# A change to a kernel

A Trainium2 kernel in Tile for eight cores. Each change is traced through the code before it is run; then its result is given, and at the end why.

## The inputs

From the reference program:

~~~python
kernel_name = 'mk_prb_d1_jaxref_r4_7d77a6'
~~~

The reference program's inputs, by name, type and shape, before any split over the cores:

~~~text
L0_attn_queries: bfloat16 [4, 1024, 256]
L0_attn_Wq: bfloat16 [256, 1024]
L0_attn_Wkv: bfloat16 [256, 2048]
L0_attn_Wout: bfloat16 [1024, 256]
L0_attn_bout: bfloat16 [256]
L0_ffn_w_gate: bfloat16 [704, 256]
L0_ffn_w_up: bfloat16 [704, 256]
L0_ffn_w_down: bfloat16 [256, 704]
~~~

## The kernel

This version passes the check below. Parts that the changes do not touch are left out, as marked.

~~~python
import numpy as np
from concourse import bass, mybir
from concourse.libnrt import (
    PhysicalAddress,
    get_dma_mask_from_physical,
    logical_to_physical_core_id,
)
from concourse.masks import make_identity
BF = mybir.dt.bfloat16
F32 = mybir.dt.float32
ALU = mybir.AluOpType
ACT = mybir.ActivationFunctionType
AX = mybir.AxisListType
ENG = mybir.EngineType
NTOK = 1024
HALF = 512
NP = 4
NKT = 8
RN22 = float(2.0**22)
SIXTH = float((1.0 + 2.0**-21) / 6.0)
GUARD_MID = float(127 << 23)
GUARD_DEV = float(96 << 23)
T0 = 16.9
ORDER = (
    117, 118, 110, 1, 6, 132, 112, 97, 4, 10, 17, 46, 125, 43, 2, 33, 12, 61, 45, 25, 26, 27, 28, 47, 135, 126,
    21, 22, 23, 24, 122, 19, 7, 9, 0, 5, 87, 3, 44, 111, 73, 15, 119, 8, 18, 14, 35, 36, 37, 38, 39, 40, 41, 42,
    29, 76, 11, 13, 98, 89, 16, 140, 141, 75, 85, 78, 50, 51, 52, 53, 31, 20, 91, 34, 48, 49, 32, 99, 65, 66, 67,
    68, 62, 60, 116, 104, 113, 54, 55, 56, 57, 64, 30, 100, 101, 102, 103, 138, 139, 114, 115, 120, 121, 133, 134,
    58, 63, 106, 107, 108, 109, 129, 80, 59, 79, 74, 130, 131, 69, 70, 71, 72, 86, 92, 123, 124, 77, 81, 82, 83,
    84, 105, 93, 94, 95, 96, 127, 128, 136, 137, 88, 90
)
DUE = (
    ((0, 1, 4, 5, 6, 7), -43.5),
    ((20, 21, 22, 25, 26, 27), -4.5),
    ((46, 47, 48), 11.5),
    ((55, 56, 57, 60, 61, 62), 1.0),
    ((63, 64, 65, 66, 67, 68, 71), -30.0),
    ((73, 74, 75, 76, 77, 78, 79, 80, 83), -0.5),
    ((98, 99, 100), -4.5),
    ((104, 105, 106, 109, 110, 111), -53.5),
    ((132, 133, 134, 135, 136, 137, 140), 56.5),
    ((143, 144, 145), -20.0),
    ((148, 149, 150), -12.5),
    ((151, 152, 153, 154, 155, 156, 157, 158, 161), 15.0),
    ((180, 181, 182, 183, 184, 185, 188), 3.5),
    ((193, 194, 195), 117.5),
    ((213, 214, 215, 216, 217, 218, 221), 74.0),
    ((224, 225, 226), -40.5),
    ((241, 242, 243, 244, 245, 246, 249), -25.0),
    ((252, 253, 254), -29.0),
    ((312,), 87.0),
)
ON = (
)
def input_shard_spec():
    return {
        "L0_attn_queries": (("core_a", "core_b"), None, None),
        "L0_ffn_w_gate": (("core_a", "core_b", "hbm"), None),
        "L0_ffn_w_up": (("core_a", "core_b", "hbm"), None),
        "L0_ffn_w_down": (("core_a", "core_b", "hbm"), None),
    }
def _rope_tables():
    inv = 1.0 / 10000.0 ** (np.arange(0, 32, 2, dtype=np.float32) / np.float32(32))
    ang = np.arange(NTOK, dtype=np.float32)[:, None] * inv[None, :].astype(np.float32)
    cos, sin = np.cos(ang).astype(np.float32), np.sin(ang).astype(np.float32)
    c = np.ones((64, NTOK), np.float32)
    s = np.zeros((64, NTOK), np.float32)
    c[0:32:2], c[1:32:2] = cos.T, cos.T
    s[0:32:2], s[1:32:2] = -sin.T, sin.T
    tab = np.stack([np.concatenate([c, c]), np.concatenate([s, s])], axis=1)
    return tab
class Op:
    def __init__(self, eng, cost, fn, deps=(), bg=None, lat=0.2, ring=None):
        self.eng, self.cost, self.fn, self.deps, self.bg, self.lat, self.ring = eng, cost, fn, list(deps), bg, lat, ring
        self.costs = eng if isinstance(eng, dict) else {"DVE": cost, "ACT": cost - 0.1} if eng == "any" else {eng: cost}
        self.end = None
        self.after = []
        self.readers = []
class Planner:
    def __init__(self, t0, rings):
        self.t = {e: t0 for e in ("PE", "DVE", "ACT", "Pool", "SP")}
        self.rings = {k: [[] for _ in range(n)] for k, n in rings.items()}
        self.fill, self.smm, self.pend = [], [], []
    def add(self, *a, **k):
        op = Op(*a, **k)
        (self.smm if op.ring == "s" else self.fill if op.eng == "PE" else self.pend).append(op)
        return op
    def ready(self, op, eng):
        t = self.t[eng]
        for d in op.deps:
            if d.end is None:
                return None
            t = max(t, d.end + (d.lat if d.eng_used != eng or eng != "PE" else 0))
        if op.ring:
            for d in self.rings[op.ring][0]:
                if d.end is None:
                    return None
                t = max(t, d.end + 0.1)
        if any(d.end is None for d in op.after):
            return None
        return t
    def emit(self, op, eng, start):
        if op.ring:
            r = self.rings[op.ring]
            r.pop(0)
            r.append(op.readers)
        op.eng_used = eng
        op.end = start + op.costs[eng]
        self.t[eng] = op.end
        op.fn(eng)
    def pick(self, eng):
        best = None
        bgs = None
        for op in self.pend:
# ... lines 115 to 119 left out
            if len(op.costs) > 1:
                t += 0.25 if eng == "ACT" else op.costs[eng] - min(op.costs.values())
            if op.bg is None:
                if best is None or t < best[0]:
                    best = (t, op)
            else:
                key = (max(t, self.t[eng] + 0.05), op.bg)
                if bgs is None or key < bgs[0]:
                    bgs = (key, op, t)
# ... lines 129 to 131 left out
    def pick_pe(self):
        c = None
        for i, op in enumerate(self.fill[: self.window]):
            t = self.ready(op, "PE")
            if t is not None and (c is None or t + self.skip * i < c[2]):
                c = (t, op, t + self.skip * i)
        if self.smm:
            t = self.ready(self.smm[0], "PE")
            if t is not None and (c is None or t <= c[0] + self.s_bias):
                return t, self.smm[0]
        return c and c[:2]
    def run(self):
        while self.fill or self.smm or self.pend:
            c = []
            p = self.pick_pe()
            if p:
                c.append((p[0], 1, "PE", p[1]))
            for i, e in enumerate(("DVE", "ACT", "Pool", "SP")):
                p = self.pick(e)
                if p:
                    c.append((p[0], 2 + i, e, p[1]))
            t, _, eng, op = min(c, key=lambda x: x[:2])
            if self.smm and op is self.smm[0]:
                self.smm.remove(op)
                self.emit(op, eng, t + (0 if self.last_s else 0.2))
                self.last_s = True
            else:
                (self.fill if eng == "PE" else self.pend).remove(op)
                if eng == "PE":
                    self.last_s = False
                self.emit(op, eng, t)
def kernel(tc, ins, outs):
# ... lines 164 to 175 left out
    with ExitStack() as es:
# ... lines 177 to 182 left out
        dram = es.enter_context(tc.tile_pool(name="dram", bufs=1, space=bass.MemoryType.DRAM))
        psS = es.enter_context(tc.psum_pool(name="psS", bufs=3))
        psM = es.enter_context(tc.psum_pool(name="psM", bufs=2))
        xt = const.tile([128, 8, 256], BF, name="xt")
        wq = const.tile([128, 2, 512], BF, name="wq")
        wk = const.tile([128, 2, 512], BF, name="wk")
        wv = const.tile([128, 2, 512], BF, name="wv")
        tab = const.tile([128, 2, NTOK], BF, name="tab")
        wf = const.tile([128, 3, 176], BF, name="wf")
        bo = const.tile([128, 256], BF, name="bo")
        wo = const.tile([128, 2, 4, 256], BF, name="wo")
        def load_x(eng, t, n, sel):
            eng.dma_start(
                out=xt[:, t : t + n, :],
                in_=x_in[0, bass.ds(sel * HALF + (t % 4) * 128, n * 128), :].rearrange("(t p) d -> p t d", p=128),
            )
        wcols = lambda w, o: w[:, bass.ds(hh * 512 + o, 512)].rearrange("(c p) n -> p c n", p=128)
        with tc.manual_schedule(engines={ENG.SP, ENG.Activation}):
            eps = const.tile([128, 1], F32, name="eps")
            nc.vector.memset(eps[:], 1e-5)
            zeros = const.tile([128, 512], BF, name="zeros")
# ... lines 204 to 206 left out
            warm = const.tile([128, 1], F32, name="warm")
# ... lines 208 to 213 left out
            nc.sync.dma_start(out=tab[:, :, 512:1024], in_=table[:, :, bass.ds(hh * HALF, HALF)])
            for i, w in enumerate((wg_in, wu_in, wd_in)):
                nc.sync.dma_start(out=wf[:, i, :], in_=w[:, :].flatten().rearrange("(p f) -> p f", p=128))
            nc.sync.dma_start(out=bo[:], in_=bo_in[None, :].broadcast_to((128, 256)))
            nc.sync.dma_start(out=wo[:, 0], in_=wo_in[bass.ds(hh * 512, 512), :].rearrange("(c p) n -> p c n", p=128))
            nc.sync.dma_start(out=wo[:, 1], in_=wo_in[bass.ds(oth * 512, 512), :].rearrange("(c p) n -> p c n", p=128))
        ident = const.tile([128, 128], BF, name="ident")
        make_identity(nc, ident[:])
        V = const.tile([128, NKT, 8, 65], BF, name="V")
        nc.gpsimd.memset(V[:, :, :, 64:65], 1.0)
        ones = const.tile([128, 1], BF, name="ones")
        nc.gpsimd.memset(ones[:], 1.0)
        fin = [const.tile([128, w], BF, name=f"fin{b}") for b, w in enumerate((512, 256, 260))]
        every = [const.tile([128, 8, w], BF, name=f"every{b}") for b, w in enumerate((512, 256))]
        last = [const.tile([64, 8, 260], BF, name=f"last{i}") for i in range(2)]
        nc.gpsimd.memset(fin[2][:, 256:260], 0.0)
        wqs = const.tile([128, 2, 128], BF, name="wqs")
        wks = const.tile([128, 2, 128], BF, name="wks")
        def swap_cols(eng, dst, src):
            a, b_ = (t.rearrange("p c (n two) -> p c n two", two=2) for t in (src, dst))
            for j in range(2):
                eng.tensor_copy(out=b_[:, :, :, j], in_=a[:, :, :, 1 - j])
        swap_cols(nc.gpsimd, wks[:], wk[:, :, 0:128])
        swap_cols(nc.gpsimd, wqs[:], wq[:, :, 0:128])
        mv = const.tile([128, 8, 2], F32, name="mv")
        rstd = const.tile([128, 8], F32, name="rstd")
        nb = const.tile([128, 8], F32, name="nb")
        xn = const.tile([128, 8, 256], BF, name="xn")
        xnT = const.tile([128, 2, NTOK], BF, name="xnT")
        def ln_stats(ts):
            sts = []
            for t in ts:
                sts.append(small.tile([128, 6], F32, name=f"st{t % 4}"))
                nc.vector.bn_stats(out=sts[-1][:], in_=xt[:, t, :])
            for t, st in zip(ts, sts):
                nc.vector.bn_aggr(out=mv[:, t, :], in_=st[:])
        def ln_rstd(b, neg):
            bs = slice(b * 4, b * 4 + 4)
            sd = small.tile([128, 4], F32, name="sd")
            nc.scalar.activation(out=sd[:], in_=mv[:, bs, 1], func=ACT.Sqrt, bias=eps[:])
            nc.vector.reciprocal(out=rstd[:, bs], in_=sd[:])
            if neg:
                nc.vector.scalar_tensor_tensor(out=nb[:, bs], in0=mv[:, bs, 0], scalar=-1.0, in1=rstd[:, bs], op0=ALU.mult, op1=ALU.mult)
        def ln_xn(t, eng):
            if eng is nc.scalar:
                nc.scalar.activation(out=xn[:, t, :], in_=xt[:, t, :], func=ACT.Identity, scale=rstd[:, t : t + 1], bias=nb[:, t : t + 1])
            else:
                eng.tensor_scalar(
                    out=xn[:, t, :], in0=xt[:, t, :], scalar1=mv[:, t, 0:1], scalar2=rstd[:, t : t + 1],
                    op0=ALU.subtract, op1=ALU.mult,
                )
        def job_xT(tp, act):
            ps = psM.tile([128, 2, 2, 128], BF, name="m", tag="m")
            for i in range(2):
                for c in range(2):
                    nc.tensor.transpose(out=ps[:, c, i, :], in_=xn[:, tp * 2 + i, c * 128 : c * 128 + 128], identity=ident[:])
            (nc.scalar.copy if act else nc.vector.tensor_copy)(
                out=xnT[:, :, tp * 256 : tp * 256 + 256], in_=ps[:].rearrange("p c i q -> p c (i q)")
            )
        pl = Planner(T0, {"m": 2, "s": 3})
        pl.window, pl.s_bias, pl.skip, pl.last_s = 57, -0.05, 0.01, False
        add = pl.add
        E = {"DVE": nc.vector, "ACT": nc.scalar, "Pool": nc.gpsimd, "SP": nc.sync}
        def copy(eng, out, in_):
            (nc.scalar.copy if eng == "ACT" else nc.vector.tensor_copy)(out=out, in_=in_)
        def mtile(shape, dt):
            return psM.tile(shape, dt, name="m", tag="m")
        QT = const.tile([128, NP, NTOK], BF, name="QT")
        KT = const.tile([128, NP, NTOK], BF, name="KT")
        done = {}
        def proj(ps, w, sl):
            for c in range(2):
                nc.tensor.matmul(ps, lhsT=w[:, c, :], rhs=xnT[:, c, sl], start=c == 0, stop=c == 1)
        def qk0(name, w, ws, dst, qb, deps):
            sl = slice(qb * 512, qb * 512 + 512)
            d = {}
            def mm(i, m):
                def f(_):
                    d["ps", i] = mtile([128, 512], F32)
                    proj(d["ps", i][:], m, sl)
                return f
            def t1(_):
                d["t1"] = rope.tile([128, 512], BF, name="t1")
                nc.vector.tensor_tensor(out=d["t1"][:], in0=d["ps", 0][:], in1=tab[:, 0, sl], op=ALU.mult)
            def ev(eng):
                d["t2"] = rope.tile([128, 512], BF, name="t2")
                copy(eng, d["t2"][:], d["ps", 1][:])
            def t2(_):
                nc.vector.tensor_tensor(out=d["t2"][:], in0=d["t2"][:], in1=tab[:, 1, sl], op=ALU.mult)
            def ad(_):
                nc.vector.tensor_tensor(out=dst[:, 0, sl], in0=d["t1"][:], in1=d["t2"][:], op=ALU.add)
            a = add("PE", 0.5, mm(0, w[:, :, 0:128]), deps, ring="m")
            b_ = add("PE", 0.5, mm(1, ws), deps, ring="m")
            o1 = add("DVE", 0.6, t1, [a])
            o2 = add("ACT", 0.48, ev, [b_])
            a.readers, b_.readers = [o1], [o2]
            o3 = add("DVE", 0.34, t2, [o2])
            done[name, 0, qb] = add("DVE", 0.34, ad, [o1, o3])
        def qk(name, w, dst, p, qb, due):
            sl = slice(qb * 512, qb * 512 + 512)
            d = {}
            def mm(_):
                d["ps"] = mtile([128, 512], F32)
                proj(d["ps"][:], w[:, :, p * 128 : p * 128 + 128], sl)
            def ev(eng):
                d["raw"] = rope.tile([128, 512], BF, name="raw")
                copy(eng, d["raw"][:], d["ps"][:])
            def sw(_):
                d["sw"] = rope.tile([128, 512], BF, name="sw")
                r2, s2 = (t[:].rearrange("(n two) f -> n two f", two=2) for t in (d["raw"], d["sw"]))
                for j in range(2):
                    nc.sync.dma_start(out=s2[:, j, :], in_=r2[:, 1 - j, :])
            def t1(eng):
                E[eng].tensor_tensor(out=dst[:, p, sl], in0=d["raw"][:], in1=tab[:, 0, sl], op=ALU.mult)
            def t2(eng):
                E[eng].tensor_tensor(out=d["sw"][:], in0=d["sw"][:], in1=tab[:, 1, sl], op=ALU.mult)
            def ad(eng):
                E[eng].tensor_tensor(out=dst[:, p, sl], in0=dst[:, p, sl], in1=d["sw"][:], op=ALU.add)
            a = add("PE", 0.5, mm, [xTop[2 * qb], xTop[2 * qb + 1]], ring="m")
            e = add("any", 0.58, ev, [a] + ringdep("rope"))
            a.readers = [e]
            dm = add("SP", 0.8, sw, [e], lat=2.3)
            o1 = add({"DVE": 0.34, "Pool": 1.11}, 0, t1, [e], bg=due)
            o2 = add({"DVE": 0.34, "Pool": 1.11}, 0, t2, [dm], bg=due)
            o3 = add({"DVE": 0.34, "Pool": 1.11}, 0, ad, [o1, o2], bg=due)
            used("rope", [o3])
            done[name, p, qb] = o3
        rings = {"rope": [[]] * 4}
        def ringdep(k):
            return list(rings[k][0])
        def used(k, ops):
            rings[k] = rings[k][1:] + [ops]
        def v(kt):
            d = {}
            def mm(_):
                d["ps"] = mtile([128, 512], F32)
                for c in range(2):
                    nc.tensor.matmul(d["ps"][:], lhsT=xnT[:, c, kt * 128 : kt * 128 + 128], rhs=wv[:, c, :], start=c == 0, stop=c == 1)
            def ev(eng):
                copy(eng, V[:, kt, :, 0:64], d["ps"][:].rearrange("p (h d) -> p h d", d=64))
            a = add("PE", 0.5, mm, [xTop[kt // 2]], ring="m")
            a.readers = [add("any", 0.58, ev, [a])]
            done["V", kt] = a.readers[0]
        def xT(tp):
            d = {}
            def mm(_):
                d["ps"] = mtile([128, 2, 2, 128], BF)
                for i in range(2):
                    for c in range(2):
                        nc.tensor.transpose(out=d["ps"][:, c, i, :], in_=xn[:, tp * 2 + i, c * 128 : c * 128 + 128], identity=ident[:])
            def ev(eng):
                copy(eng, xnT[:, :, tp * 256 : tp * 256 + 256], d["ps"][:].rearrange("p c i q -> p c (i q)"))
            a = add("PE", 0.3, mm, [xnop[tp * 2], xnop[tp * 2 + 1]], ring="m")
            xTop[tp] = add("any", 0.4, ev, [a])
            a.readers = [xTop[tp]]
        def quant(src, dst, n, deps, due):
            nb_ = n // 16
            P = 128
            d = {}
            blk = lambda a: a.rearrange("p (b k) -> p b k", k=16)
            rsb = lambda t: t[:].unsqueeze(2).broadcast_to((P, nb_, 16))
            def f1(_):
                d["am"] = small.tile([P, nb_], F32, name="q_am")
                nc.vector.tensor_reduce(out=d["am"][:], in_=blk(src()), axis=AX.X, op=ALU.max, apply_absolute_value=True)
            def f2(_):
                d["sc"] = small.tile([P, nb_], F32, name="q_sc")
                nc.vector.tensor_scalar(out=d["sc"][:], in0=d["am"][:], scalar1=SIXTH, scalar2=1e-12, op0=ALU.mult, op1=ALU.max)
            def f3(_):
                d["rs"] = small.tile([P, nb_], F32, name="q_rs")
                nc.vector.reciprocal(out=d["rs"][:], in_=d["sc"][:])
            def f4(eng):
                d["v"] = ffn.tile([P, n], F32, name="q_v")
                E[eng].tensor_tensor(out=blk(d["v"][:]), in0=blk(src()), in1=rsb(d["rs"]), op=ALU.mult)
            def f5(eng):
                d["c"] = ffn.tile([P, n], F32, name="q_c")
                if eng == "ACT":
                    nc.scalar.activation(out=d["c"][:], in_=d["v"][:], func=ACT.Abs)
                    return
                nc.vector.tensor_scalar(
                    out=d["c"][:].bitcast(mybir.dt.int32), in0=d["v"][:].bitcast(mybir.dt.int32), scalar1=0x7FFFFFFF,
                    scalar2=None, op0=ALU.bitwise_and,
                )
            def f6(_):
                nc.vector.tensor_scalar(out=d["c"][:], in0=d["c"][:], scalar1=1.0, scalar2=RN22, op0=ALU.max, op1=ALU.mult)
            def f7(_):
                nc.gpsimd.tensor_tensor(out=d["v"][:], in0=d["v"][:], in1=d["c"][:], op=ALU.add)
            def f8(_):
                nc.gpsimd.tensor_tensor(out=d["v"][:], in0=d["v"][:], in1=d["c"][:], op=ALU.subtract)
            def f9(eng):
                E[eng].tensor_tensor(out=blk(dst()), in0=blk(d["v"][:]), in1=rsb(d["sc"]), op=ALU.mult)
            m = n / 1000.0
            o = add("DVE", 0.05 + 1.08 * m, f1, deps, bg=due)
            o = add("DVE", 0.09, f2, [o], bg=due)
            o = add("DVE", 0.05 + 0.43 * m, f3, [o], bg=due)
            dp = {"DVE": 0.05 + 1.08 * m, "Pool": 2.4 * m}
            o = add(dp, 0, f4, [o] + ringdep("q"), bg=due)
            o = add("DVE", 0.05 + 0.57 * m, f5, [o], bg=due)
            o = add("DVE", 0.05 + 0.57 * m, f6, [o], bg=due)
            o = add("Pool", 2.4 * m, f7, [o])
            o = add("Pool", 2.4 * m, f8, [o])
            o = add(dp, 0, f9, [o], bg=due)
            used("q", [o])
            return o
        rings["q"] = [[]] * 2
        wqd = const.tile([128, 528], BF, name="wqd")
        wdr = dram.tile([3, 22528], BF, name="wdr")
        wrow = const.tile([88, 2, 256], BF, name="wrow")
        wdrow = const.tile([32, 768], BF, name="wdrow")
        nc.gpsimd.memset(wdrow[:, 704:768], 0.0)
        wmine = const.tile([128, 544], BF, name="wmine")
        wall = const.tile([128, 8, 544], BF, name="wall")
        def ffn_weights(deps, due):
            o = quant(lambda: wf[:].rearrange("p a b -> p (a b)"), lambda: wqd[:], 528, deps, due)
            d = {}
            def bounce(_):
                nc.sync.dma_start(out=wdr[:, :].rearrange("a (p f) -> p a f", p=128), in_=wqd[:].rearrange("p (a f) -> p a f", a=3))
                nc.sync.dma_start(out=wrow[:], in_=wdr[0:2, :].rearrange("a (p f) -> p a f", p=88))
                nc.sync.dma_start(out=wdrow[:, 0:704], in_=wdr[2, :].rearrange("(p f) -> p f", p=32))
            def mm(_):
                ps = d["ps"] = mtile([128, 1024], BF)
                for i in range(2):
                    for c in range(2):
                        o_ = (i * 2 + c) * 88
                        nc.tensor.transpose(out=ps[:, o_ : o_ + 88], in_=wrow[:, i, c * 128 : c * 128 + 128], identity=ident[0:88, 0:88])
                for c in range(6):
                    o_ = 352 + c * 32
                    nc.tensor.transpose(out=ps[:, o_ : o_ + 32], in_=wdrow[:, c * 128 : c * 128 + 128], identity=ident[0:32, 0:32])
            def ev(eng):
                copy(eng, wmine[:], d["ps"][:, 0:544])
            def send(_):
                with tc.collective(replica_groups=groups, shared_outs=[wall[:]], sems=1) as cc:
                    (recv,) = cc.sems
                    inc = cc.remote_dma_broadcast_einops(wall[:], wmine[:], remote_sem=recv, repeat="R p f -> S p R f")
                    cc.wait_inc(recv, inc, acquire=[wall[:]])
            o = add("SP", 0.3, bounce, [o], lat=5.5)
            done["wrow"] = o
            def finish():
                a = add("PE", 0.5, mm, [done["wrow"]], ring="m")
                e = add("any", 0.5, ev, [a])
                a.readers = [e]
                done["wall"] = add("Pool", 0.3, send, [e], lat=5.0)
            return finish
        blocks = [(p, o, n) for o, n in ((0, 512), (512, 256), (768, 128), (896, 128)) for p in range(NP)]
        OTX = const.tile([128, NP * 512 + 32], BF, name="OTX")
        ORX = const.tile([128, NP * 512 + 32], BF, name="ORX")
        split = lambda t: t[:, 0 : NP * 512].rearrange("p (a q) -> p a q", a=NP)
        RC = [const.tile([128, 32], F32, name=f"RC{q}") for q in range(2)]
        nc.gpsimd.memset(RC[1][:], 1.0)
        OT = [split(OTX), const.tile([128, NP, 512], BF, name="OT1")]
        OR = split(ORX)
        PT, On, pvop, exps = {}, {}, {}, {"all": []}
        pt_tile, pt_blocks = {}, {}
        for i, (p, _, n) in enumerate(blocks):
            j, u0 = ((i, 0), (4 + p // 2, p % 2 * 4), (6, p * 2), (7, p * 2))[i // 4]
            PT[i] = (j, u0)
            pt_blocks.setdefault(j, []).append(i)
        def pt(i):
            j, u0 = PT[i]
            return pt_tile[j][:, u0:8]
        def scores(i):
# ... lines 474 to 476 left out
            for u in range(NKT // per):
                d = {}
                def mm(_, u=u, d=d):
                    s = d["s"] = psS.tile([128, 2, 512], F32, name="s")
                    for j in range(per):
                        kt = u * per + j
                        for h in range(2):
                            r = slice(h * 64, h * 64 + 64)
                            nc.tensor.matmul(
                                s[:, h, j * nq : j * nq + nq], lhsT=KT[r, p, kt * 128 : kt * 128 + 128], rhs=QT[r, p, q0 : q0 + nq],
                                start=True, stop=True, tile_position=(h * 64, 0),
                            )
                def ex(_, u=u, d=d):
                    if PT[i][0] not in pt_tile:
                        pt_tile[PT[i][0]] = ptp.tile([128, NKT, 2, 512], BF, name="PT")
                    nc.scalar.activation(out=pt(i)[:, u], in_=d["s"][:], func=ACT.Exp, scale=0.125)
# ... lines 493 to 500 left out
        def pv_mm(ps, i, h, qt, kt, start, stop):
            p, q0, nq = blocks[i]
            per = 512 // nq
            o = (kt % per) * nq + qt * 128
            nc.tensor.matmul(ps, lhsT=pt(i)[:, kt // per, h, o : o + 128], rhs=V[:, kt, 2 * p + h, :], start=start, stop=stop)
        def pv(i):
# ... lines 507 to 514 left out
            for heads in banks:
# ... lines 516 to 518 left out
                def mm(_, g=0, d=d, groups_=groups_, heads=heads, nh=nh):
                    if g == 0:
                        d["ps"] = mtile([128, nh, n, 65], F32)
                    h, qt = groups_[g]
                    for kt in range(NKT):
                        pv_mm(d["ps"][:, h - heads[0], qt, :], i, h, qt, kt, kt == 0, kt == NKT - 1)
                def nrm(_, d=d, heads=heads, nh=nh):
                    ps = d["ps"]
                    if blk not in On:
                        On[blk] = small.tile([128, 4, 128], BF, name="On")
                    rec = RC[qb][:].rearrange("p (a h t) -> p a h t", a=NP, h=2)[:, p, heads[0] : heads[0] + nh, o : o + n]
                    nc.vector.reciprocal(out=rec, in_=ps[:, :, :, 64])
                    nc.vector.tensor_tensor(
                        out=On[blk][:, 0:n, heads[0] * 64 : heads[0] * 64 + nh * 64].rearrange("p t (h d) -> p h t d", h=nh),
                        in0=ps[:, :, :, 0:64], in1=rec.unsqueeze(3).broadcast_to((128, nh, n, 64)), op=ALU.mult,
                    )
                first = None
                for g in range(ng):
                    f = lambda e_, g=g, mm=mm: mm(e_, g)
                    deps = ([exps[i, u] for u in range(8 * nq // 512)] + [done["V", kt] for kt in range(NKT)]) if g == 0 else [last]
                    last = add("PE", 0.3, f, deps, ring="m" if g == 0 else None)
                    first = first or last
                    pvop[i].append(last)
                nop = add("DVE", 0.37 + 0.045 * ng, nrm, [last])
                first.readers = [nop]
                nops.append(nop)
            d2 = {}
            def tr(_):
                d2["ps"] = mtile([128, 512], BF)
                for qt in range(n):
                    nc.tensor.transpose(out=d2["ps"][:, qt * 128 : qt * 128 + 128], in_=On[blk][:, qt, :], identity=ident[:])
            def ev(eng):
                copy(eng, OT[qb][:, p, q0 % 512 : q0 % 512 + nq], d2["ps"][:, 0:nq])
            def finish():
                a = add("PE", 0.07 * n, tr, nops, ring="m")
                e = add("any", 0.1 + 0.07 * n, ev, [a])
                a.readers = [e]
                done["OT", i] = e
            return finish
        def exchange():
            def cp(_):
                nc.vector.tensor_copy(out=OTX[:, NP * 512 :], in_=RC[0][:])
            def send(_):
                with tc.collective(replica_groups=groups, shared_outs=[ORX[:]], sems=2) as cc:
                    recv, passed = cc.sems
                    met = cc.remote_sem_update_broadcast(passed).ins
                    for arm in tc.SwitchCoreId([ENG.Pool], n=512):
                        rank = arm.logical % 8
                        lp = arm.logical - rank + (rank ^ 1)
                        pd = logical_to_physical_core_id(lp, arm.node_id_4, trn_type="TRN2")
                        mask = get_dma_mask_from_physical(arm.pa.phys, pd)
                        pa = PhysicalAddress.from_phys(pd)
                        cc.remote_dma_fused([
                            bass.RemoteDMATransfer(
                                dma_engine_mask=mask, srcs=[OTX[:]],
                                dsts=[bass.Dst(ORX[:], rid=pa.rid, pnc=pa.pnc, write_sem=recv.sem)],
                                alu_op=bass.HOSTGEN_ALU_COPY,
                            )
                        ])
                    cc.wait_inc(recv, 16, acquire=[ORX[:]])
                    cc.wait_inc(passed, met.remote_sem_inc(), acquire=[ORX[:]])
            o = add("DVE", 0.1, cp, [done["OT", 3]])
            done["OR"] = add("Pool", 0.3, send, [o], lat=5.0)
        xq = const.tile([128, 4, 256], BF, name="xq")
        xqT = const.tile([128, 2, 512], BF, name="xqT")
        acc = const.tile([128, 4, 256], F32, name="acc")
        hq = [const.tile([128, 768], BF, name=f"hq{t}") for t in range(2)]
        for t in range(2):
            nc.gpsimd.memset(hq[t][:, 704:768], 0.0)
        hT = const.tile([128, 2, 6, 128], BF, name="hT")
        def xquant(tp, due):
            d = {}
            def f(i):
                def g(eng):
                    if i == 0:
                        d["x"] = ffn.tile([128, 2, 256], F32, name="xnf")
                    t = 4 + tp * 2 + i
                    if eng == "ACT":
                        nc.scalar.activation(out=d["x"][:, i, :], in_=xt[:, t, :], func=ACT.Identity, scale=rstd[:, t : t + 1], bias=nb[:, t : t + 1])
                        return
                    nc.vector.tensor_scalar(
                        out=d["x"][:, i, :], in0=xt[:, t, :], scalar1=mv[:, t, 0:1], scalar2=rstd[:, t : t + 1],
                        op0=ALU.subtract, op1=ALU.mult,
                    )
                return g
            def ac(i):
                def g(_):
                    t = tp * 2 + i
                    nc.gpsimd.tensor_tensor(out=acc[:, t, :], in0=xt[:, 4 + t, :], in1=bo[:], op=ALU.add)
                return g
            a0 = add("DVE", 0.33, f(0), [done["K", 0, 1]], bg=due)
            a1 = add("DVE", 0.33, f(1), [a0], bg=due)
            o = quant(lambda: d["x"][:].rearrange("p t d -> p (t d)"),
                      lambda: xq[:, tp * 2 : tp * 2 + 2, :].rearrange("p t d -> p (t d)"), 512, [a1], due)
            for i in range(2):
                done["acc0", tp * 2 + i] = add("Pool", 0.63, ac(i), [o])
            d2 = {}
            def mm(_):
                d2["ps"] = mtile([128, 2, 2, 128], BF)
                for i in range(2):
                    for c in range(2):
                        nc.tensor.transpose(out=d2["ps"][:, c, i, :], in_=xq[:, tp * 2 + i, c * 128 : c * 128 + 128], identity=ident[:])
            def ev(eng):
                copy(eng, xqT[:, :, tp * 256 : tp * 256 + 256], d2["ps"][:].rearrange("p c i q -> p c (i q)"))
            def finish():
                a = add("PE", 0.3, mm, [o], ring="m")
                a.readers = [add("any", 0.4, ev, [a])]
                done["xqT", tp] = a.readers[0]
            return finish
        hf = {}
        def gu(t, j):
            d = {}
            def mm(name, off):
                def f(_):
                    ps = d[name] = mtile([128, 352], F32)
                    for c in range(2):
                        nc.tensor.matmul(
                            ps[:], lhsT=xqT[:, c, t * 128 : t * 128 + 128],
                            rhs=wall[:, j * 4 : j * 4 + 4, off + c * 88 : off + c * 88 + 88], start=c == 0, stop=c == 1,
                        )
                return f
            def th(_):
                d["th"] = ffn.tile([128, 352], F32, name="th")
                nc.scalar.activation(out=d["th"][:], in_=d["g"][:], func=ACT.Tanh, scale=0.5)
            def ha(_):
                d["ha"] = ffn.tile([128, 352], F32, name="ha")
                nc.vector.scalar_tensor_tensor(out=d["ha"][:], in0=d["th"][:], scalar=1.0, in1=d["g"][:], op0=ALU.add, op1=ALU.mult)
            def hm(_):
                if t not in hf:
                    hf[t] = ffn.tile([128, 704], F32, name="hf")
                nc.vector.scalar_tensor_tensor(
                    out=hf[t][:, j * 352 : j * 352 + 352], in0=d["ha"][:], scalar=0.5, in1=d["u"][:], op0=ALU.mult, op1=ALU.mult
                )
# ... lines 652 to 658 left out
        rings["hf"] = [[]] * 2
        def hquant(t, due):
            done["hq", t] = quant(lambda: hf[t][:], lambda: hq[t % 2][:, 0:704], 704,
                                  [done["hf", t, 0], done["hf", t, 1]] + ([done["hT", t - 2]] if t >= 2 else []), due)
            used("hf", [done["hq", t]])
        def htr(t):
            d = {}
            def mm(_):
                d["ps"] = mtile([128, 6, 128], BF)
                for c in range(6):
                    nc.tensor.transpose(out=d["ps"][:, c, :], in_=hq[t % 2][:, c * 128 : c * 128 + 128], identity=ident[:])
            def ev(eng):
                copy(eng, hT[:, t % 2], d["ps"][:])
            a = add("PE", 0.45, mm, [done["hq", t]] + ([done["down", t - 2]] if t >= 2 else []), ring="m")
            a.readers = [add("any", 0.55, ev, [a])]
            done["hT", t] = a.readers[0]
        def down(t):
            d = {}
            def mm(_):
                ps = d["ps"] = mtile([128, 256], F32)
                for c in range(6):
                    nc.tensor.matmul(ps[:], lhsT=hT[:, t % 2, c, :], rhs=wall[:, :, 352 + c * 32 : 384 + c * 32], start=c == 0, stop=c == 5)
            def ad(_):
                nc.vector.tensor_tensor(out=acc[:, t, :], in0=d["ps"][:], in1=acc[:, t, :], op=ALU.add)
            a = add("PE", 0.8, mm, [done["hT", t]], ring="m")
            a.readers = [add("DVE", 0.34, ad, [a, done["acc0", t]])]
            done["down", t] = a.readers[0]
        osrc = [(1, OR, p) for p in range(NP)] + [(0, OT[1], p) for p in range(NP)]
        def out_mm(ps, t, ks):
            for k in ks:
                o, src, p = osrc[k]
                nc.tensor.matmul(ps, lhsT=src[:, p, t * 128 : t * 128 + 128], rhs=wo[:, o, p, :], start=k == 0, stop=k == 7)
        def outp(t):
            d = {}
            def mm(_):
                d["ps"] = mtile([128, 256], F32)
                out_mm(d["ps"][:], t, range(8))
            def ad(_):
                nc.vector.tensor_tensor(out=fin[max(t - 1, 0)][:, t % 2 * 256 * (t < 2) : t % 2 * 256 * (t < 2) + 256], in0=d["ps"][:], in1=acc[:, t, :], op=ALU.add)
            a = add("PE", 1.1, mm, [done["OR"], done["down", t]] + [done["OT", i] for i in (range(4, 8) if t < 2 else range(8, 12))], ring="m")
            a.readers = [add("DVE", 0.34, ad, [a])]
            done["fin", t] = a.readers[0]
        def gather(b):
            with tc.collective(replica_groups=groups, shared_outs=[every[b][:]], sems=1) as cc:
                (recv,) = cc.sems
                inc = cc.remote_dma_broadcast_einops(every[b][:], fin[b][:], remote_sem=recv, repeat="R p f -> S p R f")
                cc.wait_inc(recv, inc, acquire=[every[b][:]])
        def gather_last():
            with tc.collective(replica_groups=groups, shared_outs=[t[:] for t in last], sems=2) as cc:
                inc = [
                    cc.remote_dma_broadcast_einops(t[:], fin[2][i * 64 : i * 64 + 64, :], remote_sem=cc.sems[i], repeat="R p f -> S p R f")
                    for i, t in enumerate(last)
                ]
                for i, t in enumerate(last):
                    cc.wait_inc(cc.sems[i], inc[i], acquire=[t[:]])
        o_view = out[:, :, :].rearrange("b (h t p) d -> p t (b h) d", h=2, p=128)
        def store0():
            for r in range(8):
                nc.sync.dma_start(out=o_view[:, 0:2, r], in_=every[0][:, r, :].rearrange("p (t d) -> p t d", d=256))
        def store1():
            nc.sync.dma_start(out=o_view[:, 2, 0], in_=fin[1][:])
            nc.sync.dma_start(out=o_view[:, 2, 1:8], in_=every[1][:, 1:8, :])
        def store2():
            nc.sync.dma_start(out=o_view[:, 3, 0], in_=fin[2][:, 0:256])
            for i, eng in enumerate((nc.sync, nc.scalar)):
                eng.dma_start(out=o_view[i * 64 : i * 64 + 64, 3, 1:8], in_=last[i][:, 1:8, 0:256])
        def last_tile():
            d = {}
            def pvm(kts):
                def f(_):
                    if kts[0] == 0:
                        d["pv"] = mtile([128, 2, 65], F32)
                    for kt in kts:
                        for h in range(2):
                            nc.tensor.matmul(
                                d["pv"][:, h, :], lhsT=pt(15)[:, kt // 4, h, kt % 4 * 128 : kt % 4 * 128 + 128], rhs=V[:, kt, 6 + h, :],
                                start=kt == 0 and h == 0, stop=kt == NKT - 1, skip_group_check=True,
                            )
                return f
            def nrm(_):
                d["on"] = small.tile([128, 4, 128], BF, name="On")
                nc.vector.reciprocal(out=last_rec, in_=d["pv"][:, :, 64])
                nc.vector.tensor_tensor(
                    out=d["on"][:, 0, :].rearrange("p (h d) -> p h d", h=2), in0=d["pv"][:, :, 0:64],
                    in1=last_rec.unsqueeze(2).broadcast_to((128, 2, 64)), op=ALU.mult,
                )
            def tr(_):
                d["tr"] = mtile([128, 128], BF)
                nc.tensor.transpose(out=d["tr"][:], in_=d["on"][:, 0, :], identity=ident[:])
            def ev(_):
                nc.vector.tensor_copy(out=OT[1][:, NP - 1, 384:512], in_=d["tr"][:])
            def om(ks):
                def f(_):
                    if ks[0] == 0:
                        d["po"] = psS.tile([128, 2, 512], F32, name="s")
                    out_mm(d["po"][:, 0, 0:256], 3, ks)
                return f
            def ad(_):
                nc.vector.tensor_tensor(out=fin[2][:, 0:256], in0=d["po"][:, 0, 0:256], in1=acc[:, 3, :], op=ALU.add)
            c = add("PE", 0.9, om(range(6)), [done["OR"], done["OT", 12], done["OT", 13], pl.smm[-1]], ring="s")
            pl.smm.remove(c)
            pl.fill.append(c)
            c6 = add("PE", 0.15, om([6]), [c, done["OT", 14]])
            a = add("PE", 0.3, pvm(range(4)), [exps[15, 0]] + [done["V", kt] for kt in range(NKT)], ring="m")
            b = add("PE", 0.3, pvm(range(4, 8)), [a, exps[15, 1]])
# ... lines 764 to 767 left out
            t.readers = [e]
            g = add("DVE", 0.4, lambda _: guard_most(), [done["OR"], done["OT", 14]], bg=99)
            n.after = [g]
            add("DVE", 0.1, lambda _: guard_last(), [e])
            c7 = add("PE", 0.15, om([7]), [c6, e])
            c.readers = [add("DVE", 0.34, ad, [c7, done["down", 3]])]
            pl.goal = c.readers[0]
        dev = const.tile([128, 2, 32], F32, name="dev")
        last_rec = RC[1][:].rearrange("p (a h t) -> p a h t", a=NP, h=2)[:, NP - 1, :, 3]
        def guard_most():
            nc.vector.tensor_scalar(
                out=dev[:, 0, :], in0=ORX[:, NP * 512 :].bitcast(mybir.dt.int16), scalar1=GUARD_MID / 65536, scalar2=65536.0,
                op0=ALU.subtract, op1=ALU.mult,
            )
            nc.vector.tensor_scalar(
                out=dev[:, 1, :], in0=RC[1][:].bitcast(mybir.dt.int32), scalar1=GUARD_MID, scalar2=None, op0=ALU.subtract,
            )
            nc.vector.tensor_reduce(out=fin[2][:, 258:259], in_=dev[:].rearrange("p a b -> p (a b)"), axis=AX.X, op=ALU.max, apply_absolute_value=True)
        def guard_last():
            nc.vector.tensor_scalar(
                out=fin[2][:, 256:258], in0=last_rec.bitcast(mybir.dt.int32), scalar1=GUARD_MID, scalar2=None, op0=ALU.subtract,
            )
        def dummy():
            ps = psS.tile([128, 2, 512], F32, name="s")
            nc.tensor.matmul(ps[:, 0, :], lhsT=zeros[:, 0:128], rhs=zeros[:], start=True, stop=True)
        with tc.manual_schedule(engines={ENG.PE, ENG.DVE, ENG.Activation, ENG.SP}):
# ... lines 794 to 799 left out
            for i in range(12):
                dummy()
            job_xT(0, False)
            job_xT(1, False)
            xTop, xnop = {}, {}
            for tp in range(2):
                xTop[tp] = Op("DVE", 0, None)
                xTop[tp].end, xTop[tp].eng_used = T0, "DVE"
            st = [add("DVE", 0.83, lambda _, a=a: ln_stats((a, a + 1)), bg=-1) for a in (4, 6)]
            def sq(_):
                nonlocal_sd["sd"] = small.tile([128, 4], F32, name="sd")
                nc.scalar.activation(out=nonlocal_sd["sd"][:], in_=mv[:, 4:8, 1], func=ACT.Sqrt, bias=eps[:])
                nc.scalar.activation(out=warm[:], in_=eps[:], func=ACT.Exp)
# ... lines 813 to 815 left out
            def rc(_):
                nc.vector.reciprocal(out=rstd[:, 4:8], in_=nonlocal_sd["sd"][:])
                nc.vector.scalar_tensor_tensor(out=nb[:, 4:8], in0=mv[:, 4:8, 0], scalar=-1.0, in1=rstd[:, 4:8], op0=ALU.mult, op1=ALU.mult)
            o = add("DVE", 0.3, rc, [o])
            for t in range(4, 8):
                xnop[t] = add("any", 0.38, lambda e_, t=t: ln_xn(t, E[e_]), [o], bg=-1)
            qk0("K", wk[:], wks[:], KT, 0, [xTop[0], xTop[1]])
            qk0("Q", wq[:], wqs[:], QT, 0, [xTop[0], xTop[1]])
# ... lines 824 to 894 left out
            outp(1)
            g0 = add("Pool", 0.3, lambda _: gather(0), [done["fin", 0], done["fin", 1]], lat=6)
            add("SP", 0.3, lambda _: store0(), [g0])
            down(3)
# ... lines 899 to 910 left out
            outp(2)
            g1 = add("Pool", 0.3, lambda _: gather(1), [done["fin", 2]], lat=4)
            add("SP", 0.3, lambda _: store1(), [g1])
            scores(13)
# ... lines 915 to 922 left out
            last_tile()
            pl.fill = [pl.fill[i] for i in ORDER]
            for steps, due in DUE:
                for i in steps:
                    pl.pend[i].bg = due
            for i, eng in ON:
                pl.pend[i].costs = {eng: pl.pend[i].costs[eng]}
            pl.run()
            gather_last()
            store2()
        bad = const.tile([64, 2], F32, name="bad")
        for i, t in enumerate(last):
            nc.vector.tensor_reduce(out=bad[:, i : i + 1], in_=t[:, :, 256:260], axis=AX.XY, op=ALU.max, apply_absolute_value=True)
        bad16 = const.tile([64, 2], BF, name="bad16")
        nc.vector.tensor_scalar(out=bad16[:], in0=bad[:], scalar1=GUARD_DEV, scalar2=None, op0=ALU.is_gt)
        psb = psM.tile([1, 1], F32, name="m", tag="m")
        for i in range(2):
            nc.tensor.matmul(psb[:], lhsT=bad16[:, i : i + 1], rhs=ones[0:64, :], start=i == 0, stop=i == 1)
        cnt = const.tile([1, 1], mybir.dt.int32, name="cnt")
        nc.vector.tensor_copy(out=cnt[:], in_=psb[:])
        unsafe = nc.values_load(cnt[0:1, 0:1], min_val=0, max_val=1024)
        def slow_pair(p):
# ... lines 945 to 950 left out
            for i, dst, halves in ((0, QT, (1,)), (1, KT, (0, 1))):
                ws = (wqs, wks)[i]
                swap_cols(nc.vector, ws[:], w3[i])
                for hf_ in halves:
                    sl = slice(hf_ * 512, hf_ * 512 + 512)
                    tt = []
                    for k, w in enumerate((w3[i], ws)):
                        ps = psM.tile([128, 512], F32, name="m", tag="m")
                        proj(ps[:], w, sl)
                        tt.append(rope.tile([128, 512], BF, name=f"t{k + 1}"))
                        nc.vector.tensor_tensor(out=tt[k][:], in0=ps[:], in1=tab[:, k, sl], op=ALU.mult)
                    nc.vector.tensor_tensor(out=dst[:, 0, sl], in0=tt[0][:], in1=tt[1][:], op=ALU.add)
            for g in range(2):
                ps = psM.tile([128, 4, 128], F32, name="m", tag="m")
# ... lines 965 to 971 left out
            for t in range(4):
                on = small.tile([128, 4, 128], BF, name="On")[:, 0, :]
                for h in range(2):
                    r = slice(h * 64, h * 64 + 64)
                    s = psS.tile([128, 2, 512], F32, name="s")
# ... lines 977 to 981 left out
                    mx = small.tile([128, 1], F32, name="mx")
                    nc.vector.tensor_reduce(out=mx[:], in_=s[:].rearrange("p a b -> p (a b)"), axis=AX.X, op=ALU.max)
                    nc.vector.tensor_scalar(out=mx[:], in0=mx[:], scalar1=-0.125, scalar2=None, op0=ALU.mult)
                    pt = ptp.tile([128, NKT, 2, 512], BF, name="PT")
                    pr = pt[:, 0, :, :].rearrange("p a b -> p (a b)")
                    nc.scalar.activation(out=pr, in_=s[:].rearrange("p a b -> p (a b)"), func=ACT.Exp, scale=0.125, bias=mx[:])
                    ps = psM.tile([128, 1024], BF, name="m", tag="m")
# ... lines 989 to 992 left out
                    pv = psM.tile([128, 65], F32, name="m", tag="m")
                    for kt in range(NKT):
                        nc.tensor.matmul(pv[:], lhsT=pq[:, kt * 128 : kt * 128 + 128], rhs=V[:, kt, h, :], start=kt == 0, stop=kt == NKT - 1)
                    rc = small.tile([128, 1], F32, name="rc")
                    nc.vector.reciprocal(out=rc[:], in_=pv[:, 64:65])
                    nc.vector.tensor_scalar(out=on[:, r], in0=pv[:, 0:64], scalar1=rc[:], scalar2=None, op0=ALU.mult)
                ps = psM.tile([128, 128], BF, name="m", tag="m")
                nc.tensor.transpose(out=ps[:], in_=on, identity=ident[:])
                ot = OT[1][:, 0, t * 128 : t * 128 + 128]
                nc.vector.tensor_copy(out=ot, in_=ps[:])
                pf = psM.tile([128, 256], F32, name="m", tag="m")
                nc.tensor.matmul(pf[:], lhsT=ot, rhs=wo3, start=True, stop=True)
                nc.vector.tensor_tensor(out=acc[:, t, :], in0=pf[:], in1=acc[:, t, :], op=ALU.add)
        with tc.If(unsafe > 0):
            with tc.For_i(0, 2 * NP, 1) as p:
                slow_pair(p)
            for b, (t, n) in enumerate(((0, 2), (2, 1), (3, 1))):
# ... lines 1010 to 1017 left out
~~~

## The check

Each version is built for the chip and then run in the instruction-level simulator with its race detector on. The run must end, and the outputs must be finite and agree with the reference within bounds. A version can fail by a data race, a semaphore race, a deadlock, NaN or inf, wrong values, a read of memory that it has not written, or a refusal by the build. The simulator fills memory that was never written with NaN and refuses most reads of bytes that still belong to an earlier tile. Tile gives a tile its slot at its first write; tiles of one tag take their slots in the order in which the code first writes them, while other ready work may be reordered; a deadlock over slots is found when the kernel is built.

## Change 1, to the kernel above

~~~diff
--- before.py
+++ after.py
@@ -22,35 +22,44 @@
 GUARD_DEV = float(96 << 23)
 T0 = 16.9
 ORDER = (
-    117, 118, 110, 1, 6, 132, 112, 97, 4, 10, 17, 46, 125, 43, 2, 33, 12, 61, 45, 25, 26, 27, 28, 47, 135, 126,
-    21, 22, 23, 24, 122, 19, 7, 9, 0, 5, 87, 3, 44, 111, 73, 15, 119, 8, 18, 14, 35, 36, 37, 38, 39, 40, 41, 42,
-    29, 76, 11, 13, 98, 89, 16, 140, 141, 75, 85, 78, 50, 51, 52, 53, 31, 20, 91, 34, 48, 49, 32, 99, 65, 66, 67,
-    68, 62, 60, 116, 104, 113, 54, 55, 56, 57, 64, 30, 100, 101, 102, 103, 138, 139, 114, 115, 120, 121, 133, 134,
-    58, 63, 106, 107, 108, 109, 129, 80, 59, 79, 74, 130, 131, 69, 70, 71, 72, 86, 92, 123, 124, 77, 81, 82, 83,
-    84, 105, 93, 94, 95, 96, 127, 128, 136, 137, 88, 90
+    61, 4, 1, 132, 9, 17, 43, 110, 112, 33, 39, 40, 41, 42, 122, 105, 10, 46, 129, 19, 2, 7, 21, 22, 23, 24, 73,
+    116, 6, 0, 85, 97, 65, 66, 67, 68, 5, 15, 99, 133, 134, 8, 12, 125, 45, 18, 3, 16, 111, 117, 118, 14, 47, 35,
+    36, 37, 38, 29, 13, 11, 135, 106, 107, 108, 109, 25, 26, 27, 28, 138, 139, 123, 124, 78, 31, 126, 91, 75, 44,
+    130, 131, 50, 51, 52, 53, 63, 20, 136, 137, 76, 87, 100, 101, 102, 103, 140, 141, 98, 48, 60, 119, 49, 34, 32,
+    64, 89, 86, 54, 55, 56, 57, 79, 58, 30, 62, 104, 80, 59, 74, 114, 115, 127, 128, 69, 70, 71, 72, 92, 113, 77,
+    81, 82, 83, 84, 93, 94, 95, 96, 120, 121, 88, 90
 )
 DUE = (
-    ((0, 1, 4, 5, 6, 7), -43.5),
-    ((20, 21, 22, 25, 26, 27), -4.5),
-    ((46, 47, 48), 11.5),
-    ((55, 56, 57, 60, 61, 62), 1.0),
-    ((63, 64, 65, 66, 67, 68, 71), -30.0),
-    ((73, 74, 75, 76, 77, 78, 79, 80, 83), -0.5),
-    ((98, 99, 100), -4.5),
-    ((104, 105, 106, 109, 110, 111), -53.5),
+    ((0, 1, 4, 5, 6, 7), -43.0),
+    ((20, 21, 22, 25, 26, 27), -45.0),
+    ((46, 47, 48), -9.5),
+    ((55, 56, 57, 60, 61, 62), 22.5),
+    ((63, 64, 65, 66, 67, 68, 71), -26.0),
+    ((73, 74, 75, 76, 77, 78, 79, 80, 83), -19.0),
+    ((98, 99, 100), -20.0),
+    ((104, 105, 106, 109, 110, 111), -28.0),
     ((132, 133, 134, 135, 136, 137, 140), 56.5),
-    ((143, 144, 145), -20.0),
-    ((148, 149, 150), -12.5),
-    ((151, 152, 153, 154, 155, 156, 157, 158, 161), 15.0),
-    ((180, 181, 182, 183, 184, 185, 188), 3.5),
-    ((193, 194, 195), 117.5),
-    ((213, 214, 215, 216, 217, 218, 221), 74.0),
-    ((224, 225, 226), -40.5),
-    ((241, 242, 243, 244, 245, 246, 249), -25.0),
-    ((252, 253, 254), -29.0),
-    ((312,), 87.0),
+    ((143, 144, 145), 5.0),
+    ((148, 149, 150), -30.5),
+    ((151, 152, 153, 154, 155, 156, 157, 158, 161), 61.0),
+    ((180, 181, 182, 183, 184, 185, 188), 33.0),
+    ((193, 194, 195), 124.5),
+    ((213, 214, 215, 216, 217, 218, 221), 82.5),
+    ((224, 225, 226), -30.5),
+    ((241, 242, 243, 244, 245, 246, 249), -46.0),
+    ((252, 253, 254), -24.5),
+    ((312,), 97.5),
 )
 ON = (
+    (7, "DVE"), (17, "DVE"), (18, "ACT"), (21, "Pool"), (22, "DVE"), (26, "Pool"), (27, "Pool"), (43, "ACT"), (44,
+    "ACT"), (46, "Pool"), (47, "Pool"), (48, "DVE"), (49, "ACT"), (50, "DVE"), (51, "DVE"), (52, "DVE"), (53,
+    "DVE"), (55, "Pool"), (57, "Pool"), (60, "DVE"), (61, "DVE"), (62, "Pool"), (67, "DVE"), (79, "ACT"), (83,
+    "Pool"), (98, "DVE"), (99, "Pool"), (101, "DVE"), (105, "DVE"), (106, "Pool"), (107, "ACT"), (110, "DVE"),
+    (112, "DVE"), (135, "DVE"), (144, "Pool"), (145, "Pool"), (146, "DVE"), (150, "DVE"), (156, "DVE"), (157,
+    "DVE"), (184, "DVE"), (188, "DVE"), (190, "DVE"), (191, "DVE"), (194, "DVE"), (195, "DVE"), (217, "DVE"),
+    (221, "DVE"), (222, "DVE"), (232, "DVE"), (233, "ACT"), (244, "DVE"), (245, "DVE"), (249, "DVE"), (252,
+    "DVE"), (253, "DVE"), (260, "DVE"), (261, "DVE"), (268, "DVE"), (282, "DVE"), (286, "ACT"), (290, "DVE"),
+    (294, "DVE")
 )
 def input_shard_spec():
     return {
@@ -271,7 +280,7 @@
                 out=xnT[:, :, tp * 256 : tp * 256 + 256], in_=ps[:].rearrange("p c i q -> p c (i q)")
             )
         pl = Planner(T0, {"m": 2, "s": 3})
-        pl.window, pl.s_bias, pl.skip, pl.last_s = 57, -0.05, 0.01, False
+        pl.window, pl.s_bias, pl.skip, pl.last_s = 121, -0.05, 0.01, False
         add = pl.add
         E = {"DVE": nc.vector, "ACT": nc.scalar, "Pool": nc.gpsimd, "SP": nc.sync}
         def copy(eng, out, in_):
@@ -407,7 +416,7 @@
             o = add("DVE", 0.05 + 0.43 * m, f3, [o], bg=due)
             dp = {"DVE": 0.05 + 1.08 * m, "Pool": 2.4 * m}
             o = add(dp, 0, f4, [o] + ringdep("q"), bg=due)
-            o = add("DVE", 0.05 + 0.57 * m, f5, [o], bg=due)
+            o = add({"DVE": 0.05 + 0.57 * m, "ACT": 0.2 + 0.72 * m}, 0, f5, [o], bg=due)
             o = add("DVE", 0.05 + 0.57 * m, f6, [o], bg=due)
             o = add("Pool", 2.4 * m, f7, [o])
             o = add("Pool", 2.4 * m, f8, [o])
@@ -577,7 +586,7 @@
                         ])
                     cc.wait_inc(recv, 16, acquire=[ORX[:]])
                     cc.wait_inc(passed, met.remote_sem_inc(), acquire=[ORX[:]])
-            o = add("DVE", 0.1, cp, [done["OT", 3]])
+            o = add("DVE", 0.1, cp, [done["OT", i] for i in range(NP)])
             done["OR"] = add("Pool", 0.3, send, [o], lat=5.0)
         xq = const.tile([128, 4, 256], BF, name="xq")
         xqT = const.tile([128, 2, 512], BF, name="xqT")
~~~

### Trace

1. Hunks in order.
 - `ORDER` is a new list that permutes the PE work items in `pl.fill`. It touches the emission order on PE and so the turns on the "m" (2) and "s" (3) PSUM slots.
 - `DUE` keeps its index groups and changes the priorities `bg`.
 - `ON` goes from empty to pairs that reduce an item's `costs` to one engine.
 - `pl.window` goes from 57 to 121.
 - `f5` in `quant` gains ACT as a second engine; it touches `q_v` and `q_c`.
 - `exchange` makes `cp` depend on `done["OT", i]` for i = 0..3 instead of only 3; it touches `OTX`, `RC[0]` and the send.

2. `pl.fill = [pl.fill[i] for i in ORDER]`. A doubled number would emit an item twice and lose another. Counting the new lines gives 27, 27, 25, 25, 26 and 12, which is 142. The runs 21-24, 25-28, 35-42, 50-53, 54-57, 65-68, 69-72, 81-84, 93-96, 100-103, 106-109 and 133-141 are each complete, and the single numbers 0-20, 29-34, 43-49, 58-64, 73-80, 85-92, 97-99, 104-105 and 110-132 each occur once. The maximum is 141. The list is a permutation with the length of the old one.

3. Can the permuted order place a consumer ahead of its producer in program order? Tile derives dependences from program order, so that would be a read of old bytes. `ready` returns None while any `d.end is None`, and `emit` calls `op.fn` only after `ready` gave a time. The position in `ORDER` is therefore a preference, and the question becomes whether each `deps` list covers what its function touches. The body of `pick` is partly left out.

4. Dependencies, first item: `cp` copies `RC[0][:]` and `send` reads `OTX[:]`. `RC[0]` has no memset; its 32 columns come from `nrm` of blocks 0..3, eight columns for each p. `OTX` columns p*512 come from `ev` of block p. Under a free order block 3 could finish before block 1, and then the old single dependence would let the send be traced before block 1's `ev`. The new list names `done["OT", i] for i in range(NP)`, NP = 4, and each `ev` depends on `tr`, which depends on `nops`. Both reads follow all writers. The names must exist when `exchange()` is called; `done["OT", 0]` to `done["OT", 2]` are set in `finish()` of `pv`, and the call sites are in left-out lines. The natural order would have them set before block 3's, but this is not visible.

5. Middle items. `outp(0)` reads `OT[1]` columns 0..127 for all four p: blocks 4..7 are in `range(4, 8)`. `outp(2)` reads columns 256..383: blocks 8..11, listed. Both list `done["OR"]` and `done["down", t]`. `htr(t)` lists `done["hq", t]` and, for t = 2, `done["down", 0]` before `hT[:, 0]` is overwritten. `hquant(2)` lists `done["hT", 0]` before `hq[0]` is rewritten. These hold for any permutation.

6. Last items. `c` reads k = 0..5: `OR` and blocks 12 and 13, all listed; `c6` lists block 14; `c7` lists `e`. `guard_most` reads all of `RC[1]` but lists only `done["OR"]` and `done["OT", 14]`. Could `nrm` of block 12 or 13 be emitted after it? Nothing printed forbids that. The bytes then read are 1.0, from `nc.gpsimd.memset(RC[1][:], 1.0)`, so nothing is uninitialised; the effect would be a less complete overflow test, with no change to an output for inputs in range. Tile orders the later write after the read. No failure under the drawn inputs follows.

7. `ON`: `pl.pend[i].costs = {eng: pl.pend[i].costs[eng]}` raises KeyError for an engine absent from the item. Indices are recovered from creation order. 0,1 are `st`, 2 `sq`, 3 `rc`, 4..7 `xn`, 8..15 the two `qk0`. Group 20,21,22 is t1,t2,ad of a `qk`, so 18 is its "any" copy and 19 its DMA: (18,"ACT"), (21,"Pool"), (22,"DVE") exist. 46..48 makes 44 a copy: ACT exists. 63..68,71 is a `quant`: 67 is `f5`, DVE exists. 73,74 then 75..80: 79 is `f5`, and (79,"ACT") exists only by the new dictionary; 83 is `f9`, Pool exists.

8. Later pairs: 107 is a copy (109..111 follow), ACT exists; 135 is `f4` of 132..140, DVE; 144 and 145 Pool are rotary steps; 146 is the next copy; 156 and 157 are `f4` and `f5`; 184 and 217 are `f5`; 188, 221 and 249 are `f9`; 244 and 245 are `f4` and `f5`. All are legal. Indices such as 101, 112, 190, 232, 233, 286 and 294 come from left-out calls and cannot be placed. Adding the engine to `f5` does not alter the count of items, so the numbering stays.

9. Pool operands: GpSimd cannot access PSUM, as the Trainium skill's PSUM page states. The items pinned to Pool are `t1`, `t2`, `ad` and `f9`. They read `raw`, `sw`, `tab`, `dst`, `q_v` and `q_sc`, all SBUF tiles. Legal.

10. `f5` on ACT: the branch `if eng == "ACT"` writes `q_c` by `func=ACT.Abs` and returns, and `f6` reads `q_c`. Input and output are fp32 in SBUF. Does Abs evict the Exp table or lose accuracy? The Trainium skill's ScalarE page puts abs among the filler in every set, with a budget of 1 ULP; a fold of the sign is benign here, since `f6` takes max with 1.0 and adds a rounding constant. Dispatch passes `eng` through `op.fn(eng)`, so the branch is reached. Only one writer creates `d["c"]`.

11. Slots. PE takes "m" only when the readers of the oldest ring entry have been emitted, so a tile's release always precedes its successor in program order. Trip: first and second "m" items take the two slots; a third waits for the first's `readers`. A multi-group `pv` holds its slot until the last group, which must lie inside the window; widening from 57 to 121 brings more of the 142 items in view, so starvation is less likely. `c` takes "s" after `pl.smm[-1]`.

12. "q" allows quant k to start `f4` only after `f9` of k-2, so at most two `q_v`/`q_c` are in flight; the rope ring permits four. Tiles without a planner ring are `q_am`, `q_sc`, `q_rs` and `On`. With lower priorities such as -46.0, `f1` of a later quant may be emitted sooner, and a DVE write could need a slot whose release is emitted later, a deadlock. The pool depths stand in left-out lines, so this remains an open possibility and not a finding.

13. Weighing: the permutation, the pinned engines that can be placed, the Abs branch and the data dependences stand. Remaining faults, ranked: a slot deadlock over `small` tiles, then a KeyError from an unseen index; neither is shown. The riskiest accesses are the send's read of `OTX` and `cp`'s read of `RC[0]` under the new order, closed by `[done["OT", i] for i in range(NP)]`. The forecast is a pass, with deadlock as the main alternative.

Verdict before the run: it passes the check (chance of passing: 80 in 100).

### Result

The version passed the check.

## Why change 1 passed

A near version read memory that it had not written, or went out of bounds:

~~~text
concourse.bass_interp.WorkerFailure: Worker process crashed during simulation: 3 (exit code 1), 5 (exit code 1), 8 (exit code 1)
Worker 3 raised RuntimeError: Attempt to read data for sbuf tensor OTX_195 (id: 41) accessed memory that's partially uninitialized
(The other workers' errors are in this exception's `raised`, and on stderr.)
~~~

From that version to this one (the hunks that bear on the fault; one other is left out):

~~~diff
--- before.py
+++ after.py
@@ -23,42 +23,42 @@
 T0 = 16.9
 ORDER = (
-    62, 61, 106, 107, 108, 109, 1, 111, 9, 119, 91, 117, 118, 25, 26, 27, 28, 129, 4, 125, 6, 5, 113, 110, 97, 21,
-    22, 23, 24, 10, 73, 2, 17, 8, 76, 78, 19, 75, 12, 7, 3, 0, 46, 11, 65, 66, 67, 68, 99, 43, 104, 33, 135, 15,
-    63, 14, 16, 112, 132, 45, 85, 29, 87, 32, 13, 18, 116, 122, 89, 133, 134, 31, 44, 20, 50, 51, 52, 53, 64, 48,
-    49, 35, 36, 37, 38, 47, 60, 79, 123, 124, 140, 141, 39, 40, 41, 42, 80, 34, 100, 101, 102, 103, 98, 54, 55,
-    56, 57, 58, 59, 74, 130, 131, 77, 105, 69, 70, 71, 72, 92, 120, 121, 81, 82, 83, 84, 127, 128, 30, 114, 115,
-    126, 93, 94, 95, 96, 86, 90, 88, 136, 137, 138, 139
+    61, 4, 1, 132, 9, 17, 43, 110, 112, 33, 39, 40, 41, 42, 122, 105, 10, 46, 129, 19, 2, 7, 21, 22, 23, 24, 73,
+    116, 6, 0, 85, 97, 65, 66, 67, 68, 5, 15, 99, 133, 134, 8, 12, 125, 45, 18, 3, 16, 111, 117, 118, 14, 47, 35,
+    36, 37, 38, 29, 13, 11, 135, 106, 107, 108, 109, 25, 26, 27, 28, 138, 139, 123, 124, 78, 31, 126, 91, 75, 44,
+    130, 131, 50, 51, 52, 53, 63, 20, 136, 137, 76, 87, 100, 101, 102, 103, 140, 141, 98, 48, 60, 119, 49, 34, 32,
+    64, 89, 86, 54, 55, 56, 57, 79, 58, 30, 62, 104, 80, 59, 74, 114, 115, 127, 128, 69, 70, 71, 72, 92, 113, 77,
+    81, 82, 83, 84, 93, 94, 95, 96, 120, 121, 88, 90
 )
 DUE = (
-    ((0, 1, 4, 5, 6, 7), -29.0),
-    ((20, 21, 22, 25, 26, 27), 23.0),
+    ((0, 1, 4, 5, 6, 7), -43.0),
+    ((20, 21, 22, 25, 26, 27), -45.0),
     ((46, 47, 48), -9.5),
-    ((55, 56, 57, 60, 61, 62), 19.0),
-    ((63, 64, 65, 66, 67, 68, 71), -92.5),
-    ((73, 74, 75, 76, 77, 78, 79, 80, 83), 10.0),
-    ((98, 99, 100), -14.0),
-    ((104, 105, 106, 109, 110, 111), -67.5),
-    ((132, 133, 134, 135, 136, 137, 140), 36.5),
-    ((143, 144, 145), -31.5),
-    ((148, 149, 150), -57.0),
-    ((151, 152, 153, 154, 155, 156, 157, 158, 161), 29.5),
-    ((180, 181, 182, 183, 184, 185, 188), 47.0),
-    ((193, 194, 195), 107.0),
+    ((55, 56, 57, 60, 61, 62), 22.5),
+    ((63, 64, 65, 66, 67, 68, 71), -26.0),
+    ((73, 74, 75, 76, 77, 78, 79, 80, 83), -19.0),
+    ((98, 99, 100), -20.0),
+    ((104, 105, 106, 109, 110, 111), -28.0),
+    ((132, 133, 134, 135, 136, 137, 140), 56.5),
+    ((143, 144, 145), 5.0),
+    ((148, 149, 150), -30.5),
+    ((151, 152, 153, 154, 155, 156, 157, 158, 161), 61.0),
+    ((180, 181, 182, 183, 184, 185, 188), 33.0),
+    ((193, 194, 195), 124.5),
     ((213, 214, 215, 216, 217, 218, 221), 82.5),
-    ((224, 225, 226), 30.5),
-    ((241, 242, 243, 244, 245, 246, 249), 39.0),
-    ((252, 253, 254), -39.5),
-    ((312,), 115.5),
+    ((224, 225, 226), -30.5),
+    ((241, 242, 243, 244, 245, 246, 249), -46.0),
+    ((252, 253, 254), -24.5),
+    ((312,), 97.5),
 )
 ON = (
-    (7, "ACT"), (17, "DVE"), (18, "ACT"), (20, "Pool"), (22, "Pool"), (23, "ACT"), (25, "DVE"), (26, "Pool"), (40,
-    "DVE"), (41, "DVE"), (42, "DVE"), (44, "DVE"), (46, "Pool"), (51, "ACT"), (52, "ACT"), (53, "DVE"), (61,
-    "DVE"), (62, "Pool"), (66, "DVE"), (67, "DVE"), (78, "Pool"), (79, "DVE"), (98, "Pool"), (99, "DVE"), (100,
-    "DVE"), (101, "ACT"), (102, "DVE"), (104, "DVE"), (109, "DVE"), (111, "Pool"), (114, "ACT"), (135, "DVE"),
-    (136, "DVE"), (141, "DVE"), (143, "DVE"), (144, "Pool"), (145, "DVE"), (148, "Pool"), (149, "DVE"), (150,
-    "DVE"), (156, "DVE"), (157, "DVE"), (161, "DVE"), (183, "Pool"), (184, "DVE"), (190, "DVE"), (194, "DVE"),
-    (195, "Pool"), (221, "Pool"), (224, "DVE"), (226, "DVE"), (233, "ACT"), (245, "DVE"), (249, "Pool"), (250,
-    "DVE"), (252, "DVE"), (253, "DVE"), (260, "DVE"), (268, "ACT"), (273, "ACT"), (282, "DVE"), (290, "ACT"),
-    (301, "DVE"), (305, "ACT"), (309, "ACT")
+    (7, "DVE"), (17, "DVE"), (18, "ACT"), (21, "Pool"), (22, "DVE"), (26, "Pool"), (27, "Pool"), (43, "ACT"), (44,
+    "ACT"), (46, "Pool"), (47, "Pool"), (48, "DVE"), (49, "ACT"), (50, "DVE"), (51, "DVE"), (52, "DVE"), (53,
+    "DVE"), (55, "Pool"), (57, "Pool"), (60, "DVE"), (61, "DVE"), (62, "Pool"), (67, "DVE"), (79, "ACT"), (83,
+    "Pool"), (98, "DVE"), (99, "Pool"), (101, "DVE"), (105, "DVE"), (106, "Pool"), (107, "ACT"), (110, "DVE"),
+    (112, "DVE"), (135, "DVE"), (144, "Pool"), (145, "Pool"), (146, "DVE"), (150, "DVE"), (156, "DVE"), (157,
+    "DVE"), (184, "DVE"), (188, "DVE"), (190, "DVE"), (191, "DVE"), (194, "DVE"), (195, "DVE"), (217, "DVE"),
+    (221, "DVE"), (222, "DVE"), (232, "DVE"), (233, "ACT"), (244, "DVE"), (245, "DVE"), (249, "DVE"), (252,
+    "DVE"), (253, "DVE"), (260, "DVE"), (261, "DVE"), (268, "DVE"), (282, "DVE"), (286, "ACT"), (290, "DVE"),
+    (294, "DVE")
 )
 def input_shard_spec():
@@ -587,5 +587,5 @@
                     cc.wait_inc(recv, 16, acquire=[ORX[:]])
                     cc.wait_inc(passed, met.remote_sem_inc(), acquire=[ORX[:]])
-            o = add("DVE", 0.1, cp, [done["OT", 3]])
+            o = add("DVE", 0.1, cp, [done["OT", i] for i in range(NP)])
             done["OR"] = add("Pool", 0.3, send, [o], lat=5.0)
         xq = const.tile([128, 4, 256], BF, name="xq")
~~~

The place that could most easily break is the send of `OTX`. It runs on the Pool queue as `srcs=[OTX[:]]`, all columns at once. Columns p*512 to p*512+511 are written by the `ev` of block p, for p = 0..3, and the last 32 by `cp`.

The planner calls an item's function only after `ready` finds every listed dependence emitted. Tile orders a read only behind writes already traced. So, per the code, a dependence missing from `deps` lets a new `ORDER` trace the send first.

The line `[done["OT", i] for i in range(NP)]` makes `cp`, and so the send, follow all four writers. It covers `RC[0]` as well, because each `ev` follows its block's `nrm`.

The near version had `[done["OT", 3]]` and another `ORDER`, `DUE` and `ON`. Its message says `OTX_195` was "partially uninitialized". Its dependences covered the columns of block 3 and the last 32, so at least one of blocks 0, 1 and 2 had not been copied when the send was traced; the message does not name which, and left-out lines hide the calls.

The kernel before the change has the same single dependence. Its own `ORDER`, `DUE` and empty `ON` evidently put the copies of blocks 0 to 2 ahead of the send, so only the schedule protected it.

The rule comes from the code. The simulator's pass settles nothing about the chip.

The trace in hindsight. The forecast was right. Step 4 decided it: it saw that a free order could let the send precede an `ev`, and closed that with the four dependences. The near run bears this out for `OTX`.

One step is incomplete. Step 12 says "Tiles without a planner ring are `q_am`, `q_sc`, `q_rs` and `On`"; `t1` and `t2` of `qk0` and `xnf`, among others, have no `ringdep` either. Step 10 has a false detail: `f6` does not add a rounding constant, it takes the max with 1.0 and multiplies by `RN22`, and the add is in `f7`; its conclusion on `ACT.Abs` is not affected.

The recount of `ORDER` holds: 27 + 27 + 25 + 25 + 26 + 12 = 142.

Steps 3, 4, 7, 8 and 12 met left-out lines: `pick`, the call sites, the index origins and the pool depths. The pass settles the slot deadlock of step 12, the KeyError doubt of steps 7 and 8, and whether `done["OT", 0]` to `done["OT", 2]` existed when `exchange()` was called.

To carry over. When a planner's order list or priorities change, check that each item's dependence list names, or follows through other items, every writer whose bytes its function needs, above all for a send that reads a whole buffer filled by several items.
